# A change to a kernel

A Trainium2 kernel in Tile for eight cores. Each change is traced through the code before it is run; then its result is given, and at the end why.

## The inputs

From the reference program:

~~~python
kernel_name = 'mk_decoder_preln_d1_seqx_r4_d61a82'
~~~

The reference program's inputs, by name, type and shape, before any split over the cores:

~~~text
x: bfloat16 [8, 100, 256]
ctx_768: bfloat16 [8, 361, 192]
L0_attn_a_logit: bfloat16 [256]
L0_attn_W_dx: bfloat16 [272, 256]
L0_attn_b_dx: bfloat16 [256]
L0_attn_W_x: bfloat16 [272, 256]
L0_attn_b_x: bfloat16 [256]
L0_attn_W_gx: bfloat16 [256, 256]
L0_attn_b_gx: bfloat16 [256]
L0_attn_W_ga: bfloat16 [256, 256]
L0_attn_b_ga: bfloat16 [256]
L0_attn_W_o: bfloat16 [256, 256]
L0_attn_b_o: bfloat16 [256]
L0_xattn_Wq: bfloat16 [256, 256]
L0_xattn_bq: bfloat16 [256]
L0_xattn_Wk: bfloat16 [192, 256]
L0_xattn_bk: bfloat16 [256]
L0_xattn_Wv: bfloat16 [192, 256]
L0_xattn_bv: bfloat16 [256]
L0_xattn_Wo: bfloat16 [256, 256]
L0_xattn_bo: bfloat16 [256]
L0_ffn_Wg: bfloat16 [256, 8]
L0_ffn_bg: bfloat16 [8]
L0_ffn_W1: bfloat16 [8, 256, 1024]
L0_ffn_b1: bfloat16 [8, 1024]
L0_ffn_W2: bfloat16 [8, 1024, 256]
L0_ffn_b2: bfloat16 [8, 256]
~~~

## The kernel

This version passes the check below.

~~~python
import numpy as np
import ml_dtypes
import concourse.bass as bass
from concourse import mybir
from concourse.libnrt import PhysicalAddress
from concourse.replica_groups import get_dma_mask_from_physical, logical_to_physical_core_id
AF = mybir.ActivationFunctionType
OP = mybir.AluOpType
AX = mybir.AxisListType
BF = mybir.dt.bfloat16
F32 = mybir.dt.float32
U32 = mybir.dt.uint32
T = 100
D = 256
KV = 361
DC = 192
ET = mybir.EngineType
H = 8
E = 8
F = 1024
CAP = 240
GROUPS = [list(range(8))]
def input_shard_spec():
    ax = ("core_a", "core_b", "hbm")
    return {"x": (ax, None, None), "ctx_768": (ax, None, None)}
def _consts():
    c = np.zeros((128, 228), np.float32)
    c[:, 0:128] = np.eye(128)
    pos = np.arange(T)[:, None]
    div = np.exp(np.arange(0, 16, 2) * (-np.log(10000.0) / 16))
    pe = np.zeros((T, 16))
    pe[:, 0::2] = np.sin(pos * div)
    pe[:, 1::2] = np.cos(pos * div)
    c[0:16, 128:228] = pe.T / 100.0
    c[16:18, 128:228] = 1.0
    return c.astype(ml_dtypes.bfloat16)
def _rank_masks():
    m = np.zeros((8, 8, T), np.float32)
    for p in range(8):
        m[p, :p, :] = 1.0
    return m.astype(ml_dtypes.bfloat16)
def kernel(tc, ins, outs):
    nc = tc.nc
    out = outs[0]
    w = {k.replace("L0_", ""): v for k, v in ins.items()}
    cst_d = nc.inline_tensor(_consts(), name="cst_tab")
    msk_d = nc.inline_tensor(_rank_masks(), name="msk_tab")
    order = tc.manual_schedule(engines={ET.PE, ET.Activation, ET.DVE, ET.SP, ET.Pool})
    with tc.sbuf_pool(name="sb", bufs=1) as sb, tc.psum_pool(name="ps", bufs=1) as pp, order:
        def S(shape, dt=BF, name=None):
            return sb.tile(shape, dt, name=name)
        def P(bank, shape, dt=F32, name=None, off=0):
            return pp.tile(shape, dt, name=name, offset=bank * 2048 + off)
        def mm(o, l, r, start, stop, **kw):
            return nc.tensor.matmul(o, l, r, start=start, stop=stop, **kw)
        def col(v):
            return v[:].rearrange("(a p) -> p a", p=128)
        def row(v):
            return v[:].rearrange("(a n) -> a n", a=1)
        zt = S([128, 512], BF, "zt")
        nc.vector.memset(zt[:], 0.0)
        wxa = S([128, 256], BF, "wxa")
        nc.vector.memset(wxa[:], 0.0)
        wda = S([128, 256], BF, "wda")
        nc.vector.memset(wda[:], 0.0)
        brow = S([128, 776], BF, "brow")
        nc.vector.memset(brow[:], 0.0)
        vb1 = S([128, 128], BF, "vb1")
        nc.vector.memset(vb1[:], 0.0)
        b2 = S([128, D], BF, "b2")
        nc.vector.memset(b2[:], 0.0)
        ones_t = S([128, 128], BF, "ones")
        nc.vector.memset(ones_t[:], 1.0)
        ones = ones_t[:]
        eps = S([T, 1], F32, "eps")
        nc.vector.memset(eps[:], 1e-5)
        half = S([128, 1], F32, "half")
        nc.vector.memset(half[:], 0.5)
        ebase = S([128, 1], F32, "ebase")
        nc.vector.memset(ebase[:], float(np.exp(-1.0)))
        quart = S([128, 1], F32, "quart")
        nc.vector.memset(quart[:], 0.25)
        x_sb = S([T, D], BF, "x_sb")
        nc.sync.dma_start(out=x_sb[:], in_=w["x"][0])
        al = S([128, 2], BF, "al")
        nc.scalar.dma_start(out=al[:], in_=col(w["attn_a_logit"]))
        cst = S([128, 228], BF, "cst")
        nc.sync.dma_start(out=cst[:], in_=cst_d[:])
        ident = cst[:, 0:128]
        pet = cst[:, 128:228]
        def load2(eng, name, rows, cols, p=128):
            t = S([p, rows // p, cols], BF, name + "_sb")
            eng.dma_start(out=t[:], in_=w[name][0:rows, :].rearrange("(a p) c -> p a c", p=p))
            return t
        W1 = [S([128, 2, F], BF, f"W1_{e}") for e in range(E)]
        W2 = [S([128, 8, D], BF, f"W2_{e}") for e in range(E)]
        paced = []
        def wload(o, i):
            d = nc.sync.dma_start(out=o, in_=i)
            if len(paced) >= 5:
                tc.add_manual_dep(d.ins, paced[-5].ins.name,
                                  mybir.DependencyInfo(mybir.DependencyClass.Sync, mybir.DependencyReason.DATA),
                                  reason="keep the DMA queues short")
            paced.append(d)
        def load_w1(e):
            for q in range(2):
                wload(W1[e][:, :, q * 512:(q + 1) * 512],
                      w["ffn_W1"][e][:, q * 512:(q + 1) * 512].rearrange("(a p) f -> p a f", p=128))
        def load_w2(e):
            for q in range(2):
                wload(W2[e][:, q * 4:(q + 1) * 4, :],
                      w["ffn_W2"][e][q * 512:(q + 1) * 512, :].rearrange("(a p) d -> p a d", p=128))
        Wx = load2(nc.sync, "attn_W_x", 256, 256)
        Wgx = load2(nc.sync, "attn_W_gx", 256, 256)
        Wga = load2(nc.sync, "attn_W_ga", 256, 256)
        Wk = load2(nc.sync, "xattn_Wk", 192, 256, 96)
        Wq = load2(nc.sync, "xattn_Wq", 256, 256)
        ctx = S([128, 3, DC], BF, "ctx")
        nc.sync.dma_start(out=ctx[:, 0:2, :], in_=w["ctx_768"][0, 0:256, :].rearrange("(a p) c -> p a c", p=128))
        nc.sync.dma_start(out=ctx[:105, 2, :], in_=w["ctx_768"][0, 256:361, :])
        Wdx = load2(nc.sync, "attn_W_dx", 256, 256)
        Wo_r = load2(nc.sync, "attn_W_o", 256, 256)
        Wv = load2(nc.sync, "xattn_Wv", 192, 256, 96)
        load_w1(0)
        nc.sync.dma_start(out=vb1[0:64, :], in_=w["ffn_b1"][:, :].rearrange("e (a p) -> (e a) p", p=128))
        Wg = load2(nc.sync, "ffn_Wg", 256, E)
        Wo = load2(nc.sync, "xattn_Wo", 256, 256)
        load_w2(0)
        nc.sync.dma_start(out=b2[0:E, :], in_=w["ffn_b2"][:, :])
        for e in range(1, E - 2):
            load_w1(e)
            load_w2(e)
        load_w1(E - 2)
        load_w1(E - 1)
        load_w2(E - 2)
        for lo, hi in ((0, 4), (4, 6), (6, 8)):
            wload(W2[E - 1][:, lo:hi, :], w["ffn_W2"][E - 1][lo * 128:hi * 128, :].rearrange("(a p) d -> p a d", p=128))
        nc.gpsimd.dma_start(out=wxa[0:16, :], in_=w["attn_W_x"][256:272, :])
        nc.gpsimd.dma_start(out=wxa[16:17, :], in_=row(w["attn_b_x"]))
        nc.gpsimd.dma_start(out=brow[0:1, 0:256], in_=row(w["attn_b_gx"]))
        wps = [P(7, [128, 512], F32, "warm_ps")]
        def warm(n, cols=512):
            for _ in range(n):
                mm(wps[-1][:, :cols], zt[:, :128], zt[:, :cols], True, True)
        def stats(src, nm):
            st = S([T, 6], F32, nm + "_st")
            nc.vector.bn_stats(st[:], src)
            mv = S([T, 2], F32, nm + "_mv")
            nc.vector.bn_aggr(mv[:], st[:])
            return mv
        def rstd_act(mv, nm):
            lv = S([T, 1], F32, nm + "_lv")
            nc.scalar.activation(lv[:], mv[:, 1:2], AF.Sqrt, bias=eps[:])
            rs = S([T, 1], F32, nm + "_rs")
            nc.vector.reciprocal(rs[:], lv[:])
            return rs
        def apply(src, mv, rs, nm):
            o = S([T, D], BF, nm)
            nc.vector.tensor_scalar(o[:], src, mv[:, 0:1], rs[:], OP.subtract, OP.mult)
            return o
        def transpose2(src, bank, nm):
            tp = P(bank, [128, 2, T], BF, nm + "_tp")
            for j in range(2):
                nc.tensor.transpose(tp[:, j, :], src[:, j * 128:(j + 1) * 128], ident[:T, :T])
            dst = S([128, 2, T], BF, nm + "_T")
            nc.vector.tensor_copy(dst[:], tp[:])
            return dst
        warm(7)
        mv1 = stats(x_sb[:], "ln1")
        eal = S([128, 2], F32, "eal")
        nc.gpsimd.tensor_tensor(eal[:], ebase[:].to_broadcast([128, 2]), al[:], OP.pow)
        nc.gpsimd.dma_start(out=brow[0:1, 256:512], in_=row(w["attn_b_ga"]))
        bqT = S([128, 2], BF, "bqT")
        nc.gpsimd.dma_start(out=bqT[:], in_=col(w["xattn_bq"]))
        rs1 = rstd_act(mv1, "ln1")
        xn1 = apply(x_sb[:], mv1, rs1, "xn1")
        aexph = S([128, 2], F32, "aexph")
        nc.vector.tensor_scalar(aexph[:], eal[:], 2.0, 2.0, OP.mult, OP.add)
        nc.vector.reciprocal(aexph[:], aexph[:])
        sx2 = S([128, 2], F32, "sx2")
        nc.vector.scalar_tensor_tensor(sx2[:], aexph[:], -4.0, aexph[:], OP.mult, OP.mult)
        xT1 = transpose2(xn1, 1, "x1")
        nc.vector.tensor_scalar(sx2[:], sx2[:], 1.0, 0.0, OP.add, OP.max)
        sxh = S([128, 2], F32, "sxh")
        nc.scalar.activation(sxh[:], sx2[:], AF.Sqrt)
        nc.gpsimd.dma_start(out=wda[0:16, :], in_=w["attn_W_dx"][256:272, :])
        nc.gpsimd.dma_start(out=wda[16:17, :], in_=row(w["attn_b_dx"]))
        nc.gpsimd.dma_start(out=wda[17:18, :], in_=row(w["attn_b_o"]))
        bvT = S([128, 2], BF, "bvT")
        nc.gpsimd.dma_start(out=bvT[:], in_=col(w["xattn_bv"]))
        nc.gpsimd.dma_start(out=brow[0:1, 512:768], in_=row(w["xattn_bo"]))
        nc.gpsimd.dma_start(out=brow[0:1, 768:776], in_=row(w["ffn_bg"]))
        msk = S([128, T], BF, "msk")
        nc.gpsimd.memset(msk[:], 0.0)
        call = S([128, 16], BF, "call")
        nc.gpsimd.memset(call[:], 0.0)
        gsb = S([T, 128], BF, "gsb")
        nc.gpsimd.memset(gsb[:], 0.0)
        strict_t = S([T, T], BF, "strict")
        nc.gpsimd.memset(strict_t[:], 1.0)
        nc.gpsimd.affine_select(out=strict_t[:], in_=strict_t[:], pattern=[[1, T]], base=0,
                                channel_multiplier=-1, compare_op=OP.is_gt, fill=0.0)
        strict = strict_t[:]
        pid = nc.gpsimd.partition_id()
        spid = nc.sync.partition_id()
        xhp = P(2, [128, 2, T], F32, "xhp")
        for j in range(2):
            cs = slice(j * 128, (j + 1) * 128)
            mm(xhp[:, j, :], wxa[:, cs], pet, True, False)
            mm(xhp[:, j, :], Wx[:, 0, cs], xT1[:, 0, :], False, False)
            mm(xhp[:, j, :], Wx[:, 1, cs], xT1[:, 1, :], False, True)
        wkTp = P(6, [128, 2, DC], BF, "wkTp")
        for a in range(2):
            for b in range(2):
                nc.tensor.transpose(wkTp[:, b, a * 96:(a + 1) * 96], Wk[:, a, b * 128:(b + 1) * 128], ident[:96, :96])
        wkT = S([128, 2, DC], BF, "wkT")
        xh = S([128, 2, T], BF, "xh")
        nc.vector.tensor_tensor(xh[:], xhp[:], sxh[:].unsqueeze(2).to_broadcast([128, 2, T]), OP.mult)
        nc.vector.tensor_copy(wkT[:], wkTp[:])
        gp = P(3, [128, 4, T], F32, "gp")
        for g, Wt in enumerate((Wgx, Wga)):
            for j in range(2):
                o = gp[:, g * 2 + j, :]
                mm(o, Wt[:, 0, j * 128:(j + 1) * 128], xh[:, 0, :], True, False)
                mm(o, Wt[:, 1, j * 128:(j + 1) * 128], xh[:, 1, :], False, False)
                mm(o, brow[:, g * 256 + j * 128:g * 256 + (j + 1) * 128], ones[:, :T], False, True)
        wqTp = P(5, [128, 2, 256], BF, "wqTp")
        for a in range(2):
            for b in range(2):
                nc.tensor.transpose(wqTp[:, b, a * 128:(a + 1) * 128], Wq[:, a, b * 128:(b + 1) * 128], ident)
        wqT = S([128, 2, 256], BF, "wqT")
        nc.vector.tensor_copy(wqT[:], wqTp[:])
        Ap = P(0, [96, 2, 256], F32, "Ap")
        for a in range(2):
            for j in range(2):
                mm(Ap[:, a, :], wkT[:, j, a * 96:(a + 1) * 96], wqT[:, j, :], j == 0, j == 1)
        sc = float(1.0 / np.sqrt(32.0))
        Ahi = S([96, 2, 256], BF, "Ahi")
        Alo = S([96, 2, 256], BF, "Alo")
        th = S([128, 4, T], F32, "th")
        nc.scalar.activation(th[:], gp[:], AF.Tanh, scale=0.5)
        ag = S([128, 2, T], F32, "ag")
        nc.vector.scalar_tensor_tensor(ag[:], th[:, 2:4, :], 1.0, aexph[:].unsqueeze(2).to_broadcast([128, 2, T]), OP.add, OP.mult)
        a2 = S([128, 2, T], F32, "a2")
        nc.vector.tensor_tensor(a2[:], ag[:], ag[:], OP.mult)
        om = S([128, 2, T], F32, "om")
        nc.scalar.activation(om[:], a2[:], AF.Sqrt, bias=quart[:], scale=-0.25)
        xg = S([128, 2, T], F32, "xg")
        nc.vector.scalar_tensor_tensor(xg[:], th[:, 0:2, :], 1.0, xh[:], OP.add, OP.mult)
        nc.vector.tensor_scalar(Ahi[:], Ap[:], sc, None, OP.mult)
        rows = [128, 128, 105]
        cTp = P(6, [96, 2, 384], BF, "cTp")
        for a in range(2):
            for t in range(3):
                n = rows[t]
                nc.tensor.transpose(cTp[:, a, t * 128:t * 128 + n], ctx[:n, t, a * 96:(a + 1) * 96], ident[:n, :n])
        cT = S([96, 2, KV], BF, "cT")
        ap_ = P(4, [T, D], F32, "attn_ps")
        mm(ap_[:], xT1[:, 0, :], Wdx[:, 0, :], True, False)
        mm(ap_[:], xT1[:, 1, :], Wdx[:, 1, :], False, False)
        wvTp = P(2, [128, 2, DC], BF, "wvTp")
        for a in range(2):
            for b in range(2):
                nc.tensor.transpose(wvTp[:, b, a * 96:(a + 1) * 96], Wv[:, a, b * 128:(b + 1) * 128], ident[:96, :96])
        mm(ap_[:], pet, wda[:], False, False)
        nc.vector.tensor_tensor(xg[:], om[:], xg[:], OP.mult)
        nc.scalar.copy(cT[:], cTp[:, :, 0:KV])
        wps.append(P(1, [128, 512], F32, "warm1"))
        warm(3)
        hs = S([128, 2, T], BF, "hs")
        for j in range(2):
            nc.vector.tensor_tensor_scan(hs[:, j, :], ag[:, j, :], xg[:, j, :], 0.0, OP.mult, OP.add)
        Mhi = S([128, 2, KV], BF, "Mhi")
        Mlo = S([128, 2, KV], BF, "Mlo")
        mps = [P(5 + j, [128, KV], F32, f"mp{j}") for j in range(2)]
        def m_part(A, first, last):
            for j in range(2):
                for a in range(2):
                    mm(mps[j][:], A[:, a, j * 128:(j + 1) * 128], cT[:, a, :], first and a == 0, last and a == 1)
        mm(ap_[:], hs[:, 0, :], Wo_r[:, 0, :], False, False)
        mm(ap_[:], hs[:, 1, :], Wo_r[:, 1, :], False, True)
        m_part(Ahi, True, False)
        As = S([96, 2, 256], F32, "As")
        nc.scalar.mul(As[:], Ap[:], sc)
        nc.gpsimd.tensor_tensor(Alo[:], As[:], Ahi[:], OP.subtract)
        nc.gpsimd.dma_start(out=msk[0:8, :], in_=msk_d[bass.ds(pid, 1), :, :].rearrange("a r t -> (a r) t"))
        identf = S([128, 128], F32, "identf")
        nc.gpsimd.tensor_copy(identf[:], ident)
        wvT = S([128, 2, DC], BF, "wvT")
        nc.vector.tensor_copy(wvT[:], wvTp[:])
        up = P(7, [96, 2], F32, "up")
        for a in range(2):
            for j in range(2):
                mm(up[:, a:a + 1], wkT[:, j, a * 96:(a + 1) * 96], bqT[:, j:j + 1], j == 0, j == 1)
        u = S([96, 2], BF, "u")
        nc.scalar.mul(u[:], up[:], sc)
        m_part(Alo, False, True)
        Bp = P(2, [96, 2, 256], F32, "Bp")
        for a in range(2):
            for j in range(2):
                mm(Bp[:, a, :], wvT[:, j, a * 96:(a + 1) * 96], Wo[:, j, :], j == 0, j == 1)
        x1 = S([T, D], F32, "x1")
        nc.vector.scalar_tensor_tensor(x1[:], ap_[:], 0.5, x_sb[:], OP.mult, OP.add)
        mv2 = stats(x1[:], "ln2")
        def mlo(j):
            nc.vector.tensor_tensor(Mlo[:, j, :], mps[j][:], Mhi[:, j, :], OP.subtract)
        lv2 = S([T, 1], F32, "lv2")
        nc.scalar.activation(lv2[:], mv2[:, 1:2], AF.Sqrt, bias=eps[:])
        nc.scalar.copy(Mhi[:, 0, :], mps[0][:])
        nc.scalar.copy(Mhi[:, 1, :], mps[1][:])
        Bm = S([96, 2, 256], BF, "Bm")
        nc.scalar.copy(Bm[:, 0, :], Bp[:, 0, :])
        rs2 = S([T, 1], F32, "rs2")
        nc.vector.reciprocal(rs2[:], lv2[:])
        xn2 = apply(x1[:], mv2, rs2, "xn2")
        mlo(0)
        xT2 = transpose2(xn2, 1, "x2")
        mlo(1)
        nc.vector.tensor_copy(Bm[:, 1, :], Bp[:, 1, :])
        sp = P(3, [T, KV], F32, "sp")
        for a in range(2):
            mm(sp[:], u[:, a:a + 1].to_broadcast([96, T]), cT[:, a, :], a == 0, False)
        for m in (Mhi, Mlo):
            for j in range(2):
                mm(sp[:], xT2[:, j, :], m[:, j, :], False, m is Mlo and j == 1)
        bop = P(4, [T, D], F32, "bop")
        mm(bop[:], ones[:, :T], brow[:, 512:768], True, False)
        for j in range(2):
            mm(bop[:], bvT[:, j:j + 1].to_broadcast([128, T]), Wo[:, j, :], False, j == 1)
        VW = S([128, 3, D], BF, "VW")
        vps = [P(5, [128, 2, D], F32, "vp01"), P(6, [128, D], F32, "vp2")]
        for t in range(3):
            n = rows[t]
            o = vps[0][:n, t, :] if t < 2 else vps[1][:n, :]
            for a in range(2):
                mm(o, cT[:, a, t * 128:t * 128 + n], Bm[:, a, :], a == 0, a == 1)
        wps.append(P(2, [128, 512], F32, "warm2"))
        nmax = S([T, 1], F32, "nmax")
        nc.vector.tensor_reduce(nmax[:], sp[:], AX.X, OP.max, negate=True)
        pr = S([T, KV], BF, "pr")
        ssum = S([T, 1], F32, "ssum")
        nc.scalar.activation(pr[:], sp[:], AF.Exp, bias=nmax[:], accum_out=ssum[:])
        nc.vector.tensor_copy(VW[:, 0:2, :], vps[0][:])
        nc.scalar.copy(VW[:105, 2, :], vps[1][:105, :])
        pTp = P(1, [128, 3, T], BF, "pTp")
        pT = S([128, 3, T], BF, "pT")
        for t in range(3):
            n = rows[t]
            nc.tensor.transpose(pTp[:n, t, :], pr[:, t * 128:t * 128 + n], ident[:T, :T])
        b1p = P(0, [128, 128], BF, "b1p")
        nc.tensor.transpose(b1p[:], vb1[:], ident)
        rp = P(7, [128, 2, 8], F32, "rp")
        mm(rp[:, 0, :], ones, Wg[:, 0, :], True, False)
        mm(rp[:, 0, :], ones, Wg[:, 1, :], False, True)
        mm(rp[:T, 1, :], ones[:, :T], brow[:, 768:776], True, True)
        nc.vector.tensor_copy(pT[:, 0:2, :], pTp[:, 0:2, :])
        nc.vector.tensor_copy(pT[:105, 2, :], pTp[:105, 2, :])
        rsum = S([T, 1], F32, "rsum")
        nc.vector.reciprocal(rsum[:], ssum[:])
        x1b = S([T, D], F32, "x1b")
        nc.vector.tensor_tensor(x1b[:], bop[:], x1[:], OP.add)
        warm(1, 256)
        op_ = P(5, [T, D], F32, "xo_ps")
        for t in range(3):
            n = rows[t]
            mm(op_[:], pT[:n, t, :], VW[:n, t, :], t == 0, t == 2)
        warm(2)
        x2 = S([T, D], F32, "x2")
        nc.vector.scalar_tensor_tensor(x2[:], op_[:], rsum[:], x1b[:], OP.mult, OP.add)
        mv3 = stats(x2[:], "ln3")
        b1 = S([128, 64], F32, "b1")
        nc.vector.tensor_copy(b1[:], b1p[:, 0:64])
        Wgc = S([128, 2, E], F32, "Wgc")
        nc.vector.scalar_tensor_tensor(Wgc[:], rp[:, 0:1, :].to_broadcast([128, 2, E]), -1.0 / D, Wg[:], OP.mult, OP.add)
        bgb = S([T, E], F32, "bgb")
        nc.vector.tensor_copy(bgb[:], rp[:T, 1, :])
        x2tp = P(3, [128, 2, T], F32, "x2tp")
        for j in range(2):
            nc.tensor.transpose(x2tp[:, j, :], x2[:, j * 128:(j + 1) * 128], identf[:T, :T])
        wps.append(P(7, [128, 512], F32, "warm3"))
        warm(2)
        rs3 = rstd_act(mv3, "ln3")
        x2T = S([128, 2, T], F32, "x2T")
        nc.scalar.copy(x2T[:], x2tp[:])
        xn3 = apply(x2[:], mv3, rs3, "xn3")
        xT3 = transpose2(xn3, 1, "x3")
        lp = P(0, [T, E], F32, "lp")
        for j in range(2):
            mm(lp[:], x2T[:, j, :], Wgc[:, j, :], j == 0, j == 1)
        lg = S([T, E], F32, "lg")
        nc.vector.scalar_tensor_tensor(lg[:], lp[:], rs3[:], bgb[:], OP.mult, OP.add)
        top = S([T, 8], F32, "top")
        nc.vector.max(top[:], lg[:])
        oh = S([T, 2, E], BF, "oh")
        for k in range(2):
            nc.vector.tensor_scalar(oh[:, k, :], lg[:], top[:, k:k + 1], None, OP.is_equal)
        ohf = oh[:].rearrange("t k e -> t (k e)")
        dl = S([T, 1], F32, "dl")
        nc.vector.tensor_tensor(dl[:], top[:, 0:1], top[:, 1:2], OP.subtract)
        hps, hhs = {}, {}
        def w1(e):
            hps[e] = [P(4 + 2 * (e % 2) + b, [128, 4, T], F32, f"hp{e}_{b}") for b in range(2)]
            for f in range(8):
                o = hps[e][f // 4][:, f % 4, :]
                for j in range(2):
                    mm(o, W1[e][:, j, f * 128:(f + 1) * 128], xT3[:, j, :], j == 0, j == 1)
        def gelu(e):
            hh = S([128, 8, T], BF, f"h{e}")
            hhs[e] = hh
            z = S([128, 4, T], F32, f"z{e}")
            nc.vector.tensor_tensor(z[:], hps[e][1][:], b1[:, e * 8 + 4:e * 8 + 8].unsqueeze(2).to_broadcast([128, 4, T]), OP.add)
            for f in range(4):
                nc.scalar.activation(hh[:, f, :], hps[e][0][:, f, :], AF.Gelu_apprx_tanh, bias=b1[:, e * 8 + f:e * 8 + f + 1])
            nc.scalar.activation(hh[:, 4:8, :], z[:], AF.Gelu_apprx_tanh)
        yA = [P(1 + j, [128, 4, T], F32, f"yA{j}") for j in range(2)]
        yB = P(3, [128, 2, 2, T], F32, "yB")
        def w2t(e):
            for q in range(2) if e < 4 else (slice(0, 8),):
                fs = range(4 * q, 4 * q + 4) if e < 4 else range(8)
                for j in range(2):
                    o = yA[j][:, e, :] if e < 4 else yB[:, e - 4, j, :]
                    for f in fs:
                        mm(o, W2[e][:, f, j * 128:(j + 1) * 128], hhs[e][:, f, :], f == 0, f == 7)
        def w2n(e, y, lo, hi):
            for f in range(lo, hi):
                mm(y[:], hhs[e][:, f, :], W2[e][:, f, :], f == 0, f == 7)
        w1(0)
        gelu(0)
        cp = P(0, [128, 16], F32, "cp")
        mm(cp[:], ones[:T, :], ohf, True, True)
        cmine = S([1, 16], BF, "cmine")
        nc.vector.tensor_copy(cmine[:], cp[0:1, :])
        with tc.collective(replica_groups=GROUPS, shared_outs=[call[:]], sems=1) as cc:
            (recv,) = cc.sems
            inc = cc.remote_dma_broadcast_einops(call[0:8, :], cmine[:], remote_sem=recv, repeat="R p f -> S (R p) f")
            cc.wait_inc(recv, inc, acquire=[call[:]])
        w1(1)
        gelu(1)
        thg = S([T, 1], F32, "thg")
        nc.scalar.activation(thg[:], dl[:], AF.Tanh, scale=0.5)
        gv = S([T, 2], F32, "gv")
        nc.vector.tensor_scalar(gv[:, 0:1], thg[:], 0.5, 0.5, OP.mult, OP.add)
        nc.vector.tensor_scalar(gv[:, 1:2], thg[:], -0.5, 0.5, OP.mult, OP.add)
        ohg = S([T, 2, E], F32, "ohg")
        nc.vector.tensor_tensor(ohg[:], oh[:], gv[:].unsqueeze(2).to_broadcast([T, 2, E]), OP.mult)
        w2t(0)
        w1(2)
        gelu(2)
        w2t(1)
        w1(3)
        gelu(3)
        pos = P(0, [T, 2, E], F32, "pos")
        posf = pos[:].rearrange("t k e -> t (k e)")
        mm(posf, strict, ohf, True, False)
        mm(posf, msk[:], call[:], False, False)
        mm(pos[:, 1, :], ones[:, :T], call[:, 0:8], False, True)
        gk = S([T, 2, E], F32, "gk")
        nc.vector.scalar_tensor_tensor(gk[:], pos[:], float(CAP) - 0.5, ohg[:], OP.is_lt, OP.mult)
        gs = S([T, E], F32, "gs")
        nc.vector.tensor_tensor(gs[:], gk[:, 0, :], gk[:, 1, :], OP.add)
        nc.vector.tensor_copy(gsb[:, 0:E], gs[:])
        w2t(2)
        gB = S([128, E, T], F32, "gB")
        gbps = []
        def gate_copy(i):
            gbp, lo, hi = gbps[i]
            nc.vector.tensor_copy(gB[:, lo:hi, :], gbp[:, 0:hi - lo, :])
        def gate_rows(bank, lo, hi):
            gbp = P(bank, [128, 4, T], F32, f"gbp{lo}")
            for e in range(lo, hi):
                mm(gbp[:, e - lo, :], gsb[:, e:e + 1].to_broadcast([T, 128]), ident[:T, :T], True, True)
            gbps.append((gbp, lo, hi))
        accT = S([128, 2, T], F32, "accT")
        def yacc(q):
            t = S([128, 2, 2, T], F32, f"yt{q}")
            es = slice(2 * q, 2 * q + 2)
            if q < 2:
                for j in range(2):
                    nc.vector.tensor_tensor(t[:, :, j, :], yA[j][:, es, :], gB[:, es, :], OP.mult)
            else:
                nc.vector.tensor_tensor(t[:], yB[:], gB[:, es, :].unsqueeze(2).to_broadcast([128, 2, 2, T]), OP.mult)
            if q == 0:
                nc.gpsimd.tensor_tensor(accT[:], t[:, 0, :, :], t[:, 1, :, :], OP.add)
                return
            if q == 2:
                nc.vector.tensor_tensor(t[:, 0, :, :], t[:, 0, :, :], t[:, 1, :, :], OP.add)
            nc.gpsimd.tensor_tensor(accT[:], accT[:], t[:, 0, :, :], OP.add)
            if q == 1:
                nc.gpsimd.tensor_tensor(accT[:], accT[:], t[:, 1, :, :], OP.add)
        w1(4)
        gate_rows(0, 0, 4)
        gate_rows(3, 4, 6)
        gTp = gbps[1][0][:, 2, :]
        mm(gTp, gsb[:], ident[:T, :T], True, True)
        gT = S([128, T], BF, "gT")
        gelu(4)
        gate_copy(0)
        gate_copy(1)
        nc.vector.tensor_copy(gT[:], gTp)
        w2t(3)
        w1(5)
        gelu(5)
        yacc(0)
        yacc(1)
        w2t(4)
        w1(6)
        gelu(6)
        acc = S([T, D], F32, "acc")
        bp = P(0, [T, D], F32, "bp")
        mm(bp[:], gT[:], b2[:], True, True)
        w2t(5)
        yacc(2)
        nc.vector.tensor_tensor(acc[:], bp[:], x2[:], OP.add)
        w1(7)
        gelu(7)
        y6 = P(1, [T, D], F32, "y6")
        w2n(6, y6, 0, 8)
        acc6 = S([T, D], F32, "acc6")
        nc.vector.scalar_tensor_tensor(acc6[:], y6[:], gs[:, 6:7], acc[:], OP.mult, OP.add)
        y7 = P(2, [T, D], F32, "y7")
        w2n(7, y7, 0, 4)
        acp = P(0, [T, 2, 128], F32, "acp")
        for j in range(2):
            nc.tensor.transpose(acp[:, j, :], accT[:, j, :], identf[:])
        w2n(7, y7, 4, 8)
        accb = S([T, D], F32, "accb")
        nc.vector.tensor_tensor(accb[:], acp[:].rearrange("t a c -> t (a c)"), acc6[:], OP.add)
        fin = S([T, D], BF, "fin")
        nc.vector.scalar_tensor_tensor(fin[:], y7[:], gs[:, 7:8], accb[:], OP.mult, OP.add)
        every = S([T, 7, D], BF, "every")
        with tc.If(spid == 0):
            nc.sync.dma_start(out=out[0, :, :], in_=fin[:])
        with tc.collective(replica_groups=GROUPS, shared_outs=[every[:]], sems=1) as cc:
            (recv,) = cc.sems
            for arm in tc.SwitchCoreId([ET.Pool]):
                rank = arm.logical % 8
                chip = [logical_to_physical_core_id(arm.logical - rank + q, arm.node_id_4) for q in range(8)]
                masks = [get_dma_mask_from_physical(p, chip[0]) for p in chip]
                if rank:
                    root = PhysicalAddress.from_phys(chip[0], node_id=arm.node_id_4)
                    cc.remote_dma(every[:, rank - 1, :], fin[:], remote_sem=recv, pid=root.pnc,
                                  routing_id=root.rid, dma_engine_mask=masks[rank])
                else:
                    cc.wait_entry_barrier(synchronizes=[every[:]])
                    cc.wait_inc(recv, sum(bin(m).count("1") for m in masks[1:]), acquire=[every[:]])
        with tc.If(spid == 0):
            nc.sync.dma_start(out=out[1:8, :, :].rearrange("b t d -> t b d"), in_=every[:])
~~~

## The check

Each version is built for the chip and then run in the instruction-level simulator with its race detector on. The run must end, and the outputs must be finite and agree with the reference within bounds. A version can fail by a data race, a semaphore race, a deadlock, NaN or inf, wrong values, a read of memory that it has not written, or a refusal by the build. The simulator fills memory that was never written with NaN and refuses most reads of bytes that still belong to an earlier tile. Tile gives a tile its slot at its first write; tiles of one tag take their slots in the order in which the code first writes them, while other ready work may be reordered; a deadlock over slots is found when the kernel is built.

## Change 1, to the kernel above

~~~diff
--- before.py
+++ after.py
@@ -2,8 +2,6 @@
 import ml_dtypes
 import concourse.bass as bass
 from concourse import mybir
-from concourse.libnrt import PhysicalAddress
-from concourse.replica_groups import get_dma_mask_from_physical, logical_to_physical_core_id
 AF = mybir.ActivationFunctionType
 OP = mybir.AluOpType
 AX = mybir.AxisListType
@@ -527,21 +525,13 @@
         nc.vector.tensor_tensor(accb[:], acp[:].rearrange("t a c -> t (a c)"), acc6[:], OP.add)
         fin = S([T, D], BF, "fin")
         nc.vector.scalar_tensor_tensor(fin[:], y7[:], gs[:, 7:8], accb[:], OP.mult, OP.add)
-        every = S([T, 7, D], BF, "every")
+        every = S([T, 8, D], BF, "every")
+        cuts = (slice(0, 64), slice(64, T))
+        with tc.collective(replica_groups=GROUPS, shared_outs=[every[:]], sems=2) as cc:
+            incs = [cc.remote_dma_broadcast_einops(every[c, :, :], fin[c, :], remote_sem=sem, repeat="R p f -> S p R f")
+                    for c, sem in zip(cuts, cc.sems)]
+            for c, sem, inc in zip(cuts, cc.sems, incs):
+                cc.wait_inc(sem, inc, acquire=[every[c, :, :]])
         with tc.If(spid == 0):
-            nc.sync.dma_start(out=out[0, :, :], in_=fin[:])
-        with tc.collective(replica_groups=GROUPS, shared_outs=[every[:]], sems=1) as cc:
-            (recv,) = cc.sems
-            for arm in tc.SwitchCoreId([ET.Pool]):
-                rank = arm.logical % 8
-                chip = [logical_to_physical_core_id(arm.logical - rank + q, arm.node_id_4) for q in range(8)]
-                masks = [get_dma_mask_from_physical(p, chip[0]) for p in chip]
-                if rank:
-                    root = PhysicalAddress.from_phys(chip[0], node_id=arm.node_id_4)
-                    cc.remote_dma(every[:, rank - 1, :], fin[:], remote_sem=recv, pid=root.pnc,
-                                  routing_id=root.rid, dma_engine_mask=masks[rank])
-                else:
-                    cc.wait_entry_barrier(synchronizes=[every[:]])
-                    cc.wait_inc(recv, sum(bin(m).count("1") for m in masks[1:]), acquire=[every[:]])
-        with tc.If(spid == 0):
-            nc.sync.dma_start(out=out[1:8, :, :].rearrange("b t d -> t b d"), in_=every[:])
+            for c in cuts:
+                nc.sync.dma_start(out=out[:, c, :].rearrange("b t d -> t b d"), in_=every[c, :, :])
~~~

### Trace

1. The hunks, in order.
   - Imports: `PhysicalAddress`, `get_dma_mask_from_physical` and `logical_to_physical_core_id` go.
   - `every` grows from `[T, 7, D]` to `[T, 8, D]` in bf16, same pool `sb`, and `cuts` names partitions 0:64 and 64:100.
   - The closing collective now opens with `sems=2`, sends two broadcasts from `fin`, one per cut, and makes two waits.
   - The early store of `fin` into `out[0]` goes. So do the `SwitchCoreId` arms, the per-rank `remote_dma`, the explicit entry barrier and the single summed wait.
   - The final `tc.If(spid == 0)` now holds two stores, each `out[:, c, :]` from `every[c, :, :]`.
   - No PSUM bank is touched.

2. Names. The three removed names were used only inside the removed block: `chip`, `masks`, `root`. `bass` is still needed for `bass.ds(pid, 1)`, and `ET` for `manual_schedule`. `T`, `D`, `GROUPS` and `fin` all exist at the new lines. `spid` is set earlier by `nc.sync.partition_id()`. No dangling name remains.

3. Space. `every` goes from 7*256*2 = 3584 to 8*256*2 = 4096 bytes per partition. The two largest families are W1 and W2 at 8*4096 each, 65536 together. The `h` and `z` tiles are 1600 bytes each, 16 of them, 25600. Nine of the other weight matrices are about 1 KiB each. The `gB`, `yt`, mask and activation tiles add a few tens of KiB. The whole stays far below the 208 KiB the Trainium skill gives as usable, so 512 bytes more do not matter.

4. Shapes of the broadcast. For cut 0 the source is `fin[0:64, :]`, [64, 256], and the destination `every[0:64, :, :]`, [64, 8, 256]. The pattern `"R p f -> S p R f"` reads p = 64, f = 256, R = 8 sources, S = 8 receivers. For cut 1, p = 36, R = 8, f = 256, destination [36, 8, 256]. Both agree.
   For a fixed sender R, the destination is `every[c, R, :]`: partitions step in dim 0, then 256 contiguous elements at offset R*512 bytes. Does a later dimension step across partitions, the case for which the Trainium skill's DMA page says data lands in unrelated bytes? No: p is leading, and R and f stay inside one row. With 512-byte runs there are few descriptors, far from any limit.

5. Does the broadcast include the sender's own row? The kernel already depends on it: `call[0:8, :]` gets one row per R, and `mm(pos[:, 1, :], ones[:, :T], call[:, 0:8], False, True)` adds every rank's first-choice counts, the core's own included. `call` was zeroed before, so a missing own row would give wrong positions. The same call form therefore fills slot R = own rank, and `every[:, 0, :]` on core 0 is written by core 0's own broadcast. That replaces the removed `out[0]` store.

6. Is the order by R the output order? The rank mask uses `m[p, :p, :] = 1.0`, indexed by `pid`, against the rows of `call`, so R is the logical rank in the group. Formerly rank r went to `every[:, r - 1, :]` and from there to `out[r]`. Now it goes to `every[:, r, :]` and to `out[r]` through `out[:, c, :].rearrange("b t d -> t b d")`. First trip b = 0 is rank 0, a middle trip b = 3 is rank 3, last b = 7 is rank 7. The values match.

7. Semaphores. `incs` is built in the order `(cuts[0], cc.sems[0])`, `(cuts[1], cc.sems[1])`. The wait loop zips the same lists, so sem 0 is compared with the amount of cut 0 and sem 1 with the amount of cut 1.
   Could arrivals of cut 1 satisfy the wait for cut 0? The Trainium skill's DMA page warns that two DMAs in flight on one semaphore can fill each other's count; here each in-flight piece has its own semaphore, so that hazard is absent. Within one semaphore all senders contribute, and the wait takes the `inc` returned by that very call, as the first collective does with `inc`. No partial count is waited on.

8. Deadlock. Both broadcasts are issued before either wait, on every core, with no rank arm. If a core waited first, its peers could be starved; the list comprehension completes before the `for` of waits, so that does not occur. No broadcast is inside `tc.If(spid == 0)`, so all eight cores send.

9. The removed `cc.wait_entry_barrier(synchronizes=[every[:]])`. Is a peer now able to write `every` before the receiver is ready? The removed form had rank 0 sending nothing, and it named the barrier itself. Every core now takes part as a sender, in the form of the first collective, which lists `shared_outs=[call[:]]`, names no barrier, and receives into a tile zeroed earlier by `nc.gpsimd.memset(call[:], 0.0)`. That memset would race with remote rows if the form did not order entry, and the first collective passes the race detector. `every` has no such memset, so its exposure is smaller.

10. Unwritten bytes. Cuts 0:64 and 64:100 cover all 100 partitions, and 8 slots of 256 cover the row. `fin` is written whole by the `scalar_tensor_tensor` before the collective, and nothing rewrites it while the sends read it.

11. The final stores. Each reads `every[c, :, :]`, acquired by the wait of its own cut, on the SP queue. The two destinations are disjoint rows of `out`: for b = 0, rows 0:64 and 64:100. Together they write all of [8, 100, 256], so no row is left from the dropped `out[0]` store. Shapes are [64, 8, 256] and [36, 8, 256] on both sides, dtype unchanged. No transpose or PSUM operand is involved.

12. Other cores receive into `every` and never read it, which is harmless. They also wait for all arrivals, so none ends with its receives outstanding.

13. Weighing. The riskiest new access is the broadcast into the strided slot `every[c, R, :]`, above all the 36-partition cut starting at 64. The printed lines do not show the builder's limits on that pattern, and that is the remaining doubt. Its shape closes through `repeat="R p f -> S p R f"`, and its ordering through `cc.wait_inc(sem, inc, acquire=[every[c, :, :]])` with a separate semaphore. No fault was met, so the forecast is a pass.

Verdict before the run: it passes the check (chance of passing: 86 in 100).

### Result

The version passed the check.

## Why change 1 passed

A near version read memory that it had not written, or went out of bounds:

~~~text
concourse.bass_interp.WorkerFailure: Worker process crashed during simulation: 1 (exit code 1)
Worker 1 raised RuntimeError: Attempt to read data for sbuf tensor every_887 (id: 143) accessed memory that's partially uninitialized
~~~

From that version to this one:

~~~diff
--- before.py
+++ after.py
@@ -3,6 +3,4 @@
 import concourse.bass as bass
 from concourse import mybir
-from concourse.libnrt import PhysicalAddress
-from concourse.replica_groups import get_dma_mask_from_physical, logical_to_physical_core_id
 AF = mybir.ActivationFunctionType
 OP = mybir.AluOpType
@@ -528,20 +526,12 @@
         fin = S([T, D], BF, "fin")
         nc.vector.scalar_tensor_tensor(fin[:], y7[:], gs[:, 7:8], accb[:], OP.mult, OP.add)
-        every = S([T, 7, D], BF, "every")
+        every = S([T, 8, D], BF, "every")
+        cuts = (slice(0, 64), slice(64, T))
+        with tc.collective(replica_groups=GROUPS, shared_outs=[every[:]], sems=2) as cc:
+            incs = [cc.remote_dma_broadcast_einops(every[c, :, :], fin[c, :], remote_sem=sem, repeat="R p f -> S p R f")
+                    for c, sem in zip(cuts, cc.sems)]
+            for c, sem, inc in zip(cuts, cc.sems, incs):
+                cc.wait_inc(sem, inc, acquire=[every[c, :, :]])
         with tc.If(spid == 0):
-            nc.sync.dma_start(out=out[0, :, :], in_=fin[:])
-        with tc.collective(replica_groups=GROUPS, shared_outs=[every[:]], sems=1) as cc:
-            (recv,) = cc.sems
-            for arm in tc.SwitchCoreId([ET.Pool]):
-                rank = arm.logical % 8
-                chip = [logical_to_physical_core_id(arm.logical - rank + q, arm.node_id_4) for q in range(8)]
-                masks = [get_dma_mask_from_physical(p, chip[0]) for p in chip]
-                if rank:
-                    root = PhysicalAddress.from_phys(chip[0], node_id=arm.node_id_4)
-                    cc.remote_dma(every[:, rank - 1, 0:32], fin[:, 0:32], remote_sem=recv, pid=root.pnc,
-                                  routing_id=root.rid, dma_engine_mask=masks[rank])
-                else:
-                    cc.wait_entry_barrier(synchronizes=[every[:]])
-                    cc.wait_inc(recv, sum(bin(m).count("1") for m in masks[1:]), acquire=[every[:]])
-        with tc.If(spid == 0):
-            nc.sync.dma_start(out=out[1:8, :, :].rearrange("b t d -> t b d"), in_=every[:])
+            for c in cuts:
+                nc.sync.dma_start(out=out[:, c, :].rearrange("b t d -> t b d"), in_=every[c, :, :])
~~~

Core 0 stores all of `every`, so every byte must be written by one of the sends, core 0's own among them, and that is where the change could most easily have broken. `remote_dma_broadcast_einops(every[c, :, :], fin[c, :], ..., repeat="R p f -> S p R f")` sends all 256 columns of the cut into slot R. Eight senders fill eight slots, and the cuts 0:64 and 64:100 cover the 100 partitions.

`acquire=[every[c, :, :]]` then orders each store after its own cut. Here each `repeat=` broadcast is a push in which each sender adds 2 to every receiver's semaphore, so each cut's semaphore gains 16, and no amount is shared between the cuts.

The near version sent `every[:, rank - 1, 0:32]`: columns 32 to 255 of each of 7 slots had no writer, 224 of 256. The two diffs show that it otherwise equals the kernel above, which passes. Its amount, `sum(bin(m).count("1") for m in masks[1:])`, does not depend on columns, so the wait was met and the read went ahead. The message, "partially uninitialized" on `every_887`, fits that; it names no instruction, but `in_=every[:]` is the only read of `every` in that version.

The rule comes from the stated check and the message: a completed count says that the sends landed, not that they covered what is read. No chip run is shown.

The trace in hindsight. The forecast was right. Step 10 decided it, with step 4: partitions, slots and columns of `every` are all written, which is what the near version lacked.

On step 8's "If a core waited first, its peers could be starved": by default `cc.wait_inc` itself executes nothing and holds no engine.

Steps 5, 6 and 9 lean on the first collective's passing use of the same call. Step 9 guesses at how entry is ordered, because the builder's lines are left out. The space, shape, slot and row numbers recount correctly. The result settles the doubt in step 13 about the 36-partition cut for build and simulator only.

To carry over. When a gather's send slices or its receive tile change, compare the union of all senders' destination slices with the bytes that the final store reads; a met semaphore count does not prove coverage.
